# A change to a kernel

A Trainium2 kernel in raw Bass. Each change is traced through the code before it is run; then its result is given, and at the end why.

## The inputs

From the reference program:

~~~python
kernel_name = 'mk_decoder_preln_d4_seqx_r8_79fb5a'
~~~

The reference program's inputs, by name, type and shape:

~~~text
x: float32 [32, 128, 128]
ctx_1024: float32 [32, 128, 128]
fside_Bx16_0: float32 [32, 16]
mask_BxS2_bf1: bool [32, 128]
L0_attn_Wq: float32 [128, 1024]
L0_attn_Wk: float32 [128, 1024]
L0_attn_Wv: float32 [128, 1024]
L0_attn_conv_q_w: float32 [1024, 1, 4]
L0_attn_conv_q_b: float32 [1024]
L0_attn_conv_k_w: float32 [1024, 1, 4]
L0_attn_conv_k_b: float32 [1024]
L0_attn_conv_v_w: float32 [1024, 1, 4]
L0_attn_conv_v_b: float32 [1024]
L0_attn_Wa: float32 [128, 8]
L0_attn_ba: float32 [8]
L0_attn_Wb: float32 [128, 8]
L0_attn_bb: float32 [8]
L0_attn_Wg: float32 [128, 1024]
L0_attn_Wo: float32 [1024, 128]
L0_attn_ln_g: float32 [128]
L0_attn_ln_b: float32 [128]
L0_xattn_Wq: float32 [128, 512]
L0_xattn_Wkv: float32 [128, 1024]
L0_xattn_null_kv: float32 [2, 64]
L0_xattn_ln_q_g: float32 [512]
L0_xattn_ln_q_b: float32 [512]
L0_xattn_ln_out_g: float32 [512]
L0_xattn_ln_out_b: float32 [512]
L0_xattn_Wout: float32 [512, 128]
L0_ffn_gamma: float32 [128]
L0_ffn_beta: float32 [128]
L0_ffn_Wr: float32 [128, 8]
L0_ffn_br: float32 [8]
L0_ffn_W1: float32 [8, 128, 512]
L0_ffn_b1: float32 [8, 512]
L0_ffn_W2: float32 [8, 512, 128]
L0_ffn_b2: float32 [8, 128]
L1_attn_Wi: float32 [384, 128]
L1_attn_conv_w: float32 [192, 1, 4]
L1_attn_conv_b: float32 [192]
L1_attn_Wg: float32 [384, 192]
L1_attn_bg: float32 [384]
L1_attn_forget_base: float32 [192]
L1_attn_Wo: float32 [128, 192]
L1_xattn_Wq: float32 [128, 128]
L1_xattn_bq: float32 [128]
L1_xattn_Wk: float32 [128, 128]
L1_xattn_bk: float32 [128]
L1_xattn_Wv: float32 [128, 128]
L1_xattn_bv: float32 [128]
L1_xattn_Wo: float32 [128, 128]
L1_xattn_bo: float32 [128]
L1_ffn_in_proj_w: float32 [384, 128]
L1_ffn_in_proj_b: float32 [384]
L1_ffn_out_w: float32 [128, 128]
L1_ffn_out_b: float32 [128]
L1_ffn_ln1_g: float32 [128]
L1_ffn_ln1_b: float32 [128]
L1_ffn_router_w: float32 [8, 128]
L1_ffn_router_b: float32 [8]
L1_ffn_w1: float32 [8, 128, 128]
L1_ffn_b1: float32 [8, 128]
L1_ffn_w2: float32 [8, 128, 128]
L1_ffn_b2: float32 [8, 128]
L1_ffn_ln2_g: float32 [128]
L1_ffn_ln2_b: float32 [128]
L2_attn_Wq: float32 [128, 128]
L2_attn_Wk: float32 [128, 128]
L2_attn_Wv: float32 [128, 128]
L2_attn_Wo: float32 [128, 128]
L2_xattn_ln1_w: float32 [128]
L2_xattn_ln1_b: float32 [128]
L2_xattn_ln2_w: float32 [128]
L2_xattn_ln2_b: float32 [128]
L2_xattn_Wq: float32 [128, 1024]
L2_xattn_Wkv: float32 [128, 2048]
L2_xattn_Wout: float32 [1024, 128]
L2_ffn_weight: float32 [128, 128]
L2_ffn_bias: float32 [128]
L3_attn_Wq: float32 [128, 128]
L3_attn_bq: float32 [128]
L3_attn_Wk: float32 [128, 128]
L3_attn_bk: float32 [128]
L3_attn_Wv: float32 [128, 128]
L3_attn_bv: float32 [128]
L3_attn_Wo: float32 [128, 128]
L3_attn_bo: float32 [128]
L3_xattn_Wq: float32 [128, 128]
L3_xattn_Wkv: float32 [128, 256]
L3_ffn_Wr: float32 [128, 8]
L3_ffn_W1: float32 [8, 128, 512]
L3_ffn_b1: float32 [8, 512]
L3_ffn_W2: float32 [8, 512, 128]
L3_ffn_b2: float32 [8, 128]
L3_ffn_fw1: float32 [128, 512]
L3_ffn_fb1: float32 [512]
L3_ffn_fw2: float32 [512, 128]
L3_ffn_fb2: float32 [128]
~~~

## The kernel

This version passes the check below. Parts that the changes do not touch are left out, as marked.

~~~python
from contextlib import ExitStack
import numpy as np
import concourse.bass as bass
from concourse import mybir
F32 = mybir.dt.float32
BF16 = mybir.dt.bfloat16
U8 = mybir.dt.uint8
U32 = mybir.dt.uint32
ALU = mybir.AluOpType
ACT = mybir.ActivationFunctionType
AX_X = mybir.AxisListType.X
ds = bass.ds
P = 128
NB = 32
QUAD = 4
NQ = NB // QUAD
QT = QUAD * P
H16 = 16
HD = 8
UNITS = 16
# ... lines 21 to 31 left out
        sb = core.sb
# ... lines 33 to 57 left out
def transpose_quad(pe, core, out, src):
    for t in range(QUAD):
        last = pe.transpose(out[:, t * P:(t + 1) * P], src(t), core.ident[:, :])
    return last
class Attend:
    def __init__(self, core, ctx, name, nk, dv, scale, q, k, v, out):
        self.nk, self.dv, self.scale = nk, dv, scale
        self.q, self.k, self.v, self.out = q, k, v, out
        self.maxes = core.sb(ctx, name + "_maxes", [P, 2, 4])
        self.probs = core.sb(ctx, name + "_probs", [P, 3, 4 * nk])
        self.probs_t = core.sb(ctx, name + "_probs_t", [P, 2, 4 * P])
        self.rz = core.sb(ctx, name + "_rz", [P, 2, 4])
        self.score_banks = [core.ps[:, 0, :], core.ps[:, 1, :]]
        self.turn_banks = [core.ps[:, 2, :], core.ps[:, 3, :]]
        self.out_banks = [core.ps[:, 4, :], core.ps[:, 5, :]]
ATTEND_SEMS = "scores_ready max_ready centered probs_ready turned turned_copied attended z_ready head_out"
# ... lines 74 to 102 left out
def attend_vector(dve, it, core, a, s):
    nk, w = a.nk, a.dv + 1
    def center(n):
        dve.wait_ge(s["scores_ready"], it * UNITS + n + 1)
        sc = a.score_banks[n % 2][:, 0:4 * nk].rearrange("p (h k) -> p h k", h=4)
        dve.tensor_reduce(a.maxes[:, n % 2, :], sc, AX_X, ALU.max).then_inc(s["max_ready"], 1)
        dve.wait_ge(s["max_ready"], it * UNITS + n + 1)
        dve.wait_ge(s["turned"], it * UNITS + max(n - 2, 0))
        dve.tensor_tensor(a.probs[:, n % 3, :].rearrange("p (h k) -> p h k", h=4), sc,
                          a.maxes[:, n % 2, :].unsqueeze(2).broadcast_to([P, 4, nk]),
                          ALU.subtract).then_inc(s["centered"], 1)
    def normalise(n):
        dve.wait_ge(s["attended"], it * UNITS + n + 1)
        o = a.out_banks[n % 2][:, 0:4 * w].rearrange("p (h e) -> p h e", h=4)
        dve.reciprocal(a.rz[:, n % 2, :], o[:, :, a.dv]).then_inc(s["z_ready"], 1)
        dve.wait_ge(s["z_ready"], it * UNITS + n + 1)
        dve.tensor_tensor(a.out(n), o[:, :, 0:a.dv],
                          a.rz[:, n % 2, :].unsqueeze(2).broadcast_to([P, 4, a.dv]),
                          ALU.mult).then_inc(s["head_out"], 1)
    for n in range(UNITS + 5):
        if n < UNITS:
            center(n)
        if n >= 5:
            normalise(n - 5)
def attend_scalar(act, it, core, a, s):
    def exps(n):
        act.wait_ge(s["centered"], it * UNITS + n + 1)
        act.activation(a.probs[:, n % 3, :], a.probs[:, n % 3, :], ACT.Exp, scale=a.scale).then_inc(s["probs_ready"], 1)
    def copy(n):
        act.wait_ge(s["turned"], it * UNITS + n + 1)
        act.wait_ge(s["attended"], it * UNITS + max(n - 1, 0))
        act.activation(a.probs_t[0:a.nk, n % 2, :], a.turn_banks[n % 2][0:a.nk, :], ACT.Copy)\
           .then_inc(s["turned_copied"], 1)
    for n in range(UNITS + 2):
        if n < UNITS:
            exps(n)
        if n >= 2:
            copy(n - 2)
def pad_heads(w):
    c = w.shape[0]
    z = np.zeros((c, 4, 4, 32), w.dtype)
    z[:, :, :, :HD] = w.reshape(c, 4, 4, HD).transpose(0, 2, 1, 3)
    return z.reshape(c, 512)
# ... lines 146 to 156 left out
        self.parts, self.at, self.width = [], {}, 0
    def add(self, name, a):
        a = np.asarray(a)
        z = np.zeros((P, a.shape[1]), np.float32)
        z[:a.shape[0]] = a
        self.at[name] = (self.width, a.shape[0], a.shape[1])
        self.width += a.shape[1]
        self.parts.append(z)
    def array(self):
        return np.ascontiguousarray(np.concatenate(self.parts, axis=1))
class Narrow:
    def __init__(self, core, ctx, name, nk, q, kt, mask=None, mask_rows=0):
        sb = core.sb
        self.nk, self.q, self.kt, self.mask = nk, q, kt, mask
        self.mask_rows = mask_rows
        self.keys = sb(ctx, name + "_keys", [P, 2, H16, nk])
        self.values = sb(ctx, name + "_values", [nk, UNITS, 4 * (32 + HD)])
        self.negmax = sb(ctx, name + "_negmax", [P, 3, 4])
        self.sums = sb(ctx, name + "_sums", [P, 3, 4])
        self.rz = sb(ctx, name + "_rz", [P, 3, 4])
        self.probs = sb(ctx, name + "_probs", [P, 3, 4 * nk])
        self.probs_t = sb(ctx, name + "_probs_t", [P, 2, 4 * P])
        self.score_banks = [core.ps[:, b, :] for b in range(3)]
        self.turn_banks = [core.ps[:, b, :] for b in (3, 4)]
        self.out_bank = core.ps[:, 5, :]
    def value_slots(self):
        return self.values[:, :, :].rearrange("p n (g e) -> p n g e", g=4)[:, :, :, 0:HD]
NARROW_SEMS = ("keys_wide scores_ready max_ready exp_ready rz_ready probs_ready turned turned_copied attended "
               "out_copied")
def narrow_gpsimd(pool, it, core, a, s, keys_ready, per_quad, hmask):
    pool.wait_ge(keys_ready, it * per_quad + per_quad)
    for t in range(QUAD):
        pool.wait_ge(s["scores_ready"], it * UNITS + 4 * max(t - 1, 0))
        pool.tensor_tensor(a.keys[:, t % 2, :, :], a.kt(t).unsqueeze(1).broadcast_to([P, H16, a.nk]),
                           hmask.unsqueeze(2).broadcast_to([P, H16, a.nk]), ALU.mult).then_inc(s["keys_wide"], 1)
# ... lines 192 to 198 left out
        last = pe.matmul(a.score_banks[n % 3][:, 0:4 * nk], a.q(t),
                         a.keys[:, t % 2, 4 * j:4 * j + 4, :].rearrange("p h k -> p (h k)"),
                         start=True, stop=a.mask is None)
# ... lines 202 to 228 left out
def narrow_vector(dve, it, core, a, s):
    def maxes(n):
        dve.wait_ge(s["scores_ready"], it * UNITS + n + 1)
        sc = a.score_banks[n % 3][:, 0:4 * a.nk].rearrange("p (h k) -> p h k", h=4)
        dve.tensor_reduce(a.negmax[:, n % 3, :], sc, AX_X, ALU.max, negate=True).then_inc(s["max_ready"], 1)
    def normalise(n):
        dve.wait_ge(s["exp_ready"], (it * UNITS + n + 1) * 4)
        dve.reciprocal(a.rz[:, n % 3, :], a.sums[:, n % 3, :]).then_inc(s["rz_ready"], 1)
        dve.wait_ge(s["rz_ready"], it * UNITS + n + 1)
        p = a.probs[:, n % 3, :].rearrange("p (h k) -> p h k", h=4)
        dve.tensor_tensor(p, p, a.rz[:, n % 3, :].unsqueeze(2).broadcast_to([P, 4, a.nk]), ALU.mult)\
           .then_inc(s["probs_ready"], 1)
    for n in range(UNITS + 1):
        if n < UNITS:
            maxes(n)
        if n >= 1:
            normalise(n - 1)
def narrow_scalar(act, it, core, a, s):
    def exps(n):
        act.wait_ge(s["max_ready"], it * UNITS + n + 1)
        act.wait_ge(s["turned"], it * UNITS + max(n - 2, 0))
        for g in range(4):
            act.activation(a.probs[:, n % 3, g * a.nk:(g + 1) * a.nk], a.score_banks[n % 3][:, g * a.nk:(g + 1) * a.nk],
                           ACT.Exp, bias=a.negmax[:, n % 3, g:g + 1], accum_out=a.sums[:, n % 3, g:g + 1])\
               .then_inc(s["exp_ready"], 1)
    def copy(n):
        act.wait_ge(s["turned"], it * UNITS + n + 1)
        act.wait_ge(s["attended"], it * UNITS + max(n - 1, 0))
        act.activation(a.probs_t[0:a.nk, n % 2, :], a.turn_banks[n % 2][0:a.nk, :], ACT.Copy)\
           .then_inc(s["turned_copied"], 1)
    for n in range(UNITS + 2):
        if n < UNITS:
            exps(n)
        if n >= 2:
            copy(n - 2)
def head_mask():
    return (np.arange(P)[:, None] // HD == np.arange(H16)[None, :]).astype(np.float32)
DH = 8
HALF = 4
# ... lines 268 to 294 left out
        sb = lambda name, *shape: core.sb(ctx, name, [P, *shape])
        xn, xt = sb("xn", QUAD, P), sb("xt", QT)
        heads = {nm: sb("heads_" + nm, DH, QT) for nm in "vkqg"}
        z, za, zl = sb("z", QUAD * 16), sb("za", QUAD * 16), sb("zl", QUAD * 16)
# ... lines 299 to 302 left out
        wt = [sb("wt", HALF, P) for _ in range(2)]
# ... lines 304 to 314 left out
        bank = lambda b: core.ps[:, b, :]
        bank4 = lambda b: core.ps[:, b, :].rearrange("p (h t) -> p h t", h=HALF)
        ga, kb, ez, vo = 0, 1, 2, 3
        at = lambda t: slice(t * P, (t + 1) * P)
# ... lines 319 to 552 left out
                        dve.tensor_tensor(x, x, bank(7)[:, 0:P], ALU.add).then_inc(s["x_done"], 1)
# ... lines 554 to 589 left out
XI = 512
XC = XI // P
XH = 8
# ... lines 593 to 614 left out
        xt = core.sb(ctx, "xt", [P, QT])
# ... lines 616 to 619 left out
        qt = core.sb(ctx, "qt", [P, XC, QT])
# ... lines 621 to 626 left out
        kt = core.sb(ctx, "kt", [P, QUAD, XI])
# ... lines 628 to 630 left out
        ot = core.sb(ctx, "ot", [P, XC, QT])
# ... lines 632 to 803 left out
        sb = core.sb
        self.logits, self.iota = logits, iota
        self.top = sb(ctx, name + "_top", [P, QUAD])
# ... lines 807 to 842 left out
    last = dve.tensor_tensor(out, r.iota.unsqueeze(1).broadcast_to([P, QUAD, NE]),
                             r.idxf[:, :, which:which + 1].broadcast_to([P, QUAD, NE]), ALU.is_equal)
# ... lines 845 to 853 left out
        xt = core.sb(ctx, "xt", [P, QT])
# ... lines 855 to 862 left out
        shift = core.sb(ctx, "shift", [NE, P])
# ... lines 864 to 1018 left out
KW = 4
# ... lines 1020 to 1027 left out
def l1_attn(core, w):
    nc = core.nc
    with ExitStack() as ctx:
# ... lines 1031 to 1033 left out
        xt = core.sb(ctx, "xt", [P, QT])
# ... lines 1035 to 1047 left out
        with nc.Block() as block:
# ... lines 1049 to 1079 left out
            def _(act):
# ... lines 1081 to 1085 left out
                with act.Fori(0, NQ) as it:
                    act.wait_ge(s["turned"], it + 1)
                    act.activation(xt[:, :], pt, ACT.Copy).then_inc(s["xt_ready"], 1)
                    for c in range(2):
                        act.wait_ge(s["gu_proj"], it * 4 + c + 1)
                        act.activation(u[:, c, :], banks[2 + c], ACT.Identity, scale=w("cw")[:, c * KW + KW - 1:c * KW + KW],
                                       bias=w("cb")[:, c:c + 1]).then_inc(s["tap0"], 1)
# ... lines 1093 to 1095 left out
                    for c in range(4):
                        act.wait_ge(s["fg_proj"], it * 4 + c + 1)
                        act.activation((tf if c < 2 else ti)[:, c % 2, :], banks[4 + c], ACT.Tanh, scale=0.5,
                                       bias=half_bg[:, c:c + 1]).then_inc(s["tanh_done"], 1)
                    act.wait_ge(s["tanh_done"], it * 4 + 4)
                    for c in range(2):
                        act.activation(alpha[:, c, :], tf[:, c, :], ACT.Exp, scale=decay[:, c:c + 1],
                                       bias=decay[:, c:c + 1]).then_inc(s["alpha_done"], 1)
# ... lines 1104 to 1165 left out
def l1_xattn(core, w):
    nc = core.nc
    with ExitStack() as ctx:
# ... lines 1169 to 1171 left out
        xt = core.sb(ctx, "xt", [P, QT])
# ... lines 1173 to 1177 left out
        qt = core.sb(ctx, "qt", [P, QT])
        kt = core.sb(ctx, "kt", [P, QT])
        ot = core.sb(ctx, "ot", [P, QT])
        n = Norm(core, ctx, "n", None, lambda t: xn[:, t, :])
        at = lambda t: slice(t * P, (t + 1) * P)
        a = Narrow(core, ctx, "a", P, q=lambda t: qt[:, at(t)], kt=lambda t: kt[:, at(t)],
                   mask=(ones3[:, :], lambda t: mask_row[:, at(t)]), mask_rows=3)
        scale = 1.0 / float(np.sqrt(HD))
        pa, pb = core.ps[:, 6, :], core.ps[:, 7, :]
# ... lines 1187 to 1258 left out
def l1_ffn_weights(p, i):
    wq, wk, wv = np.split(i["L1_ffn_in_proj_w"], 3)
# ... lines 1261 to 1282 left out
def l1_ffn(core, w):
    nc = core.nc
    pa, pb = core.ps[:, 6, :], core.ps[:, 7, :]
    with ExitStack() as ctx:
# ... lines 1287 to 1323 left out
        with ExitStack() as ctx2:
# ... lines 1325 to 1327 left out
            qt = core.sb(ctx2, "qt", [P, QT])
            kt = core.sb(ctx2, "kt", [P, QT])
# ... lines 1330 to 1334 left out
            scale = 1.0 / float(np.sqrt(HD))
# ... lines 1336 to 1385 left out
        ot = core.sb(ctx, "ot", [P, QT])
# ... lines 1387 to 1403 left out
        with nc.Block() as block:
            @block.gpsimd
            def _(pool):
                with pool.Fori(0, NQ) as it:
                    pool.wait_ge(s["attn_out"], it)
                    pool.tensor_copy(ot[:, :], ot_all[:, ds(it * QUAD, QUAD), :].rearrange("c b p -> c (b p)"))\
                        .then_inc(s["ot_ready"], 1)
# ... lines 1411 to 1413 left out
            def _(pe):
                with pe.Fori(0, NQ) as it:
                    pe.wait_ge(s["ot_ready"], it + 1)
# ... lines 1417 to 1470 left out
            def _(dve):
                with dve.Fori(0, NQ) as it:
# ... lines 1473 to 1485 left out
                    dve.tensor_tensor(hot[:, :, :], r.iota.unsqueeze(1).broadcast_to([P, QUAD, NE]),
                                      chosen[:, :].unsqueeze(2).broadcast_to([P, QUAD, NE]), ALU.is_equal).then_inc(s["hot"], 1)
# ... lines 1488 to 1508 left out
                    dve.tensor_tensor(x, x, out[:, :, :], ALU.add).then_inc(s["x_done"], 1)
        phase_end(core, s)
RATIO = min(8, max(1, P // 64))
NPOOL = P // RATIO
# ... lines 1513 to 1520 stand in the diff
    p.add("same", (group[:, None] == group[None, :]).astype(np.float32))
    pool = np.zeros((P, NKC), np.float32)
    pool[np.arange(P), group] = 1.0
    p.add("pool", pool)
    p.add("before", np.tril(np.ones((P, P), np.float32), -1))
    p.add("iota", rows(np.arange(NHH, dtype=np.float32)))
def l2_attn(core, w):
    nc = core.nc
# ... lines 1529 to 1542 stand in the diff
        wt = core.sb(ctx, "wt", [P, P])
# ... lines 1544 to 1558 stand in the diff
        ent = core.sb(ctx, "ent", [P, QUAD, 4])
        imp = core.sb(ctx, "imp", [P, 4, QUAD])
        wide = core.sb(ctx, "wide", [P, QUAD, P])
        gt = core.sb(ctx, "gt", [P, QUAD, P])
# ... lines 1563 to 1584 stand in the diff
            @block.sync
            def _(sp):
                core.prefetch(sp)
            @block.gpsimd
# ... lines 1589 to 1596 stand in the diff
                    pe.wait_ge(s["normed"], it * QUAD + QUAD)
                    transpose_quad(pe, core, pa, lambda t: xn[:, t, :]).then_inc(s["xt_turned"], 1)
                    pe.wait_ge(s["xt_ready"], it + 1)
                    pe.wait_ge(s["x_done"], it)
                    for b in range(2):
                        for t in (2 * b, 2 * b + 1):
# ... lines 1603 to 1627 stand in the diff
                        t, j = m // 4, m % 4
                        for g in range(4):
# ... lines 1630 to 1671 stand in the diff
                    for b in range(2):
                        act.wait_ge(s["kv_proj"], it * 2 + b + 1)
# ... lines 1674 to 1786 stand in the diff
                    dve.wait_ge(s["f_ent"], it * UNITS + UNITS)
                    dve.tensor_reduce(imp[:, 0, :], ent[:, :, :], AX_X, ALU.add).then_inc(s["imp_a"], 1)
                    dve.wait_ge(s["f_rz"], it + 1)
                    dve.tensor_reduce(imp[:, 1, :], zrec[:, :, :], AX_X, ALU.add).then_inc(s["imp_a"], 1)
                    dve.wait_ge(s["imp_a"], it * 2 + 2)
                    dve.wait_ge(s["f_colsum"], it * UNITS + UNITS)
# ... lines 1793 to 1798 left out
                    mine = imp[:, 3, :].unsqueeze(2).broadcast_to([P, QUAD, P])
                    dve.tensor_tensor(wide[:, :, :], core.ones.unsqueeze(1).broadcast_to([P, QUAD, P]), mine, ALU.mult)\
# ... lines 1801 to 1806 left out
                    dve.tensor_tensor(eq[:, :, :], eq[:, :, :], w("before").unsqueeze(1).broadcast_to([P, QUAD, P]),
# ... lines 1808 to 1811 left out
                    dve.wait_ge(s["cmp_sum"], it + 1)
                    dve.tensor_reduce(rank[:, :], gt[:, :, :], AX_X, ALU.add).then_inc(s["rank_ready"], 1)
                    dve.wait_ge(s["rank_ready"], it + 1)
# ... lines 1815 to 1825 stand in the diff
D64 = 64
NCH = H16 * D64 // P
def l2_xattn_weights(p, i):
    def halves(w):
        return w.reshape(P, 2, NCH, D64).transpose(0, 2, 1, 3).reshape(P, H16 * D64)
    p.add("wq", halves(i["L2_xattn_Wq"]))
    p.add("wk", halves(i["L2_xattn_Wkv"][:, :H16 * D64]))
    p.add("wv", i["L2_xattn_Wkv"][:, H16 * D64:])
    p.add("wout", chunks(i["L2_xattn_Wout"], NCH))
    fs = i["fside_Bx16_0"].T.reshape(2, 1, NCH, NB)
    p.add("fs", np.broadcast_to(fs, (2, D64, NCH, NB)).reshape(P, NCH * NB))
    for name in ("ln1_w", "ln1_b", "ln2_w", "ln2_b"):
        p.add(name, i["L2_xattn_" + name][:, None])
def l2_xattn(core, w):
    nc = core.nc
    with ExitStack() as ctx:
        s = Sems(core, ctx, "l2x", "stats moments veps rstd normed stats2 moments2 veps2 rstd2 normed2 "
                 "stats3 moments3 veps3 rstd3 normed3 xt_turned xt_ready c_turned ct_ready "
                 "q_proj q_act q_vec k_proj k_ready v_proj v_ready o_turned ot_ready out_proj x_done fs_ready ctx_loaded " + ATTEND_SEMS)
# ... lines 1845 to 1848 left out
        xt = core.sb(ctx, "xt", [P, QT])
        ct = core.sb(ctx, "ct", [P, QT])
        qt = core.sb(ctx, "qt", [P, NCH, QT])
        kt = core.sb(ctx, "kt", [P, NCH, QT])
        v = core.sb(ctx, "v", [P, QUAD, H16, D64 + 1])
        o = core.sb(ctx, "o", [P, QUAD, H16 * D64])
        ot = core.sb(ctx, "ot", [P, NCH, QT])
        fs1 = core.sb(ctx, "fs1", [P, NCH, NB])
        fs = w("fs").rearrange("p (c b) -> p c b", c=NCH)
# ... lines 1858 to 1863 left out
        a = Attend(core, ctx, "a", P, D64, float(D64) ** -0.5,
                   q=lambda u, g: head_rows(qt, u, g),
# ... lines 1866 to 1868 left out
        pa, pb, po = core.ps[:, 6, :], core.ps[:, 7, :], core.ps[:, 0, :]
        pab = [pa, pb]
        with nc.Block() as block:
# ... lines 1872 to 1882 left out
            def _(pe):
                with pe.Fori(0, NQ) as it:
# ... lines 1885 to 1887 left out
                    pe.wait_ge(s["ot_ready"], it * NCH)
# ... lines 1889 to 1891 left out
                    for c in range(NCH):
                        pe.wait_ge(s["k_ready"], it * NCH + c)
                        pe.matmul(pa, w("wk")[:, c * P:(c + 1) * P], ct[:, :], start=True, stop=True).then_inc(s["k_proj"], 1)
# ... lines 1895 to 1899 left out
                        pe.matmul(pb, w("wq")[:, c * P:(c + 1) * P], xt[:, :], start=True, stop=True).then_inc(s["q_proj"], 1)
                    pe.wait_ge(s["k_ready"], it * NCH + NCH)
# ... lines 1902 to 1908 left out
                    pe.wait_ge(s["x_done"], it)
                    attend_tensor(pe, it, core, a, s)
                    pe.wait_ge(s["head_out"], it * UNITS + UNITS)
                    for c in range(NCH):
                        pe.wait_ge(s["ot_ready"], it * NCH + max(c - 1, 0))
                        transpose_quad(pe, core, pab[c % 2], lambda t: o[:, t, c * P:(c + 1) * P]).then_inc(s["o_turned"], 1)
                    pe.wait_ge(s["ot_ready"], it * NCH + NCH)
# ... lines 1916 to 1919 left out
                    last.then_inc(s["out_proj"], 1)
            @block.scalar
            def _(act):
                act.wait_ge(s["fs_ready"], 1)
                with act.Fori(0, NQ) as it:
                    act.wait_ge(s["c_turned"], it + 1)
                    act.activation(ct[:, :], pa, ACT.Identity, scale=w("ln1_w"), bias=w("ln1_b")).then_inc(s["ct_ready"], 1)
                    act.wait_ge(s["xt_turned"], it + 1)
                    act.activation(xt[:, :], pb, ACT.Identity, scale=w("ln2_w"), bias=w("ln2_b")).then_inc(s["xt_ready"], 1)
                    for c in range(0, NCH, 2):
                        act.wait_ge(s["q_proj"], it * NCH + c + 1)
                        for t in range(QUAD):
                            last = act.activation(qt[:, c, t * P:(t + 1) * P], pb[:, t * P:(t + 1) * P], ACT.Identity,
                                                  scale=fs1[:, c, ds(it * QUAD + t, 1)], bias=fs[:, c, ds(it * QUAD + t, 1)])
# ... lines 1934 to 1958 left out
                        dve.tensor_copy(kt[:, c, :], pa).then_inc(s["k_ready"], 1)
# ... lines 1960 to 1975 left out
def l2_ffn(core, w):
    nc = core.nc
    with ExitStack() as ctx:
# ... lines 1979 to 1987 left out
        wq = core.sb(ctx, "wq", [P, P])
# ... lines 1989 to 1993 left out
        pa, pb, pw = core.ps[:, 6, :], core.ps[:, 7, :], core.ps[:, 5, :]
# ... lines 1995 to 2063 left out
                        dve.tensor_tensor(y[:, t, :], y[:, t, :], w("bias"), ALU.add).then_inc(s["biased"], 1)
                    dve.wait_ge(s["biased"], it * QUAD + QUAD)
                    x = core.x[:, ds(it * QUAD, QUAD), :]
                    dve.tensor_tensor(x, x, y[:, :, :], ALU.add).then_inc(s["x_done"], 1)
# ... lines 2068 to 2082 left out
def l3_attn(core, w):
    nc = core.nc
    pa, pb = core.ps[:, 6, :], core.ps[:, 7, :]
    NU = 4
    PAIRS = NQ // 2
    with ExitStack() as ctx:
# ... lines 2089 to 2092 left out
        with ExitStack() as ctx1:
            s = Sems(core, ctx1, "l3n", "stats moments veps rstd normed turned xt_ready stored v_proj v_ready")
            xn = core.sb(ctx1, "xn", [P, QUAD, P])
            xt = core.sb(ctx1, "xt", [P, QT])
# ... lines 2097 to 2133 left out
        with ExitStack() as ctx2:
# ... lines 2135 to 2137 left out
            wq = core.sb(ctx2, "wq", [P, P])
            wk = core.sb(ctx2, "wk", [P, P])
# ... lines 2140 to 2158 left out
                        pool.tensor_copy(wq[:, :], w("wq")[:, ds(u * P, P)]).then_inc(s["w_ready"], 1)
                        pool.tensor_copy(wk[:, :], w("wk")[:, ds(u * P, P)]).then_inc(s["w_ready"], 1)
# ... lines 2161 to 2288 left out
        ot = core.sb(ctx, "ot", [P, QT])
# ... lines 2290 to 2328 left out
        xt = core.sb(ctx, "xt", [P, QT])
        ct = core.sb(ctx, "ct", [P, QT])
        qt = core.sb(ctx, "qt", [P, QT])
        kt = core.sb(ctx, "kt", [P, QT])
        ot = core.sb(ctx, "ot", [P, QT])
        n = Norm(core, ctx, "n", None, lambda t: xn[:, t, :])
        at = lambda t: slice(t * P, (t + 1) * P)
        a = Narrow(core, ctx, "a", P, q=lambda t: qt[:, at(t)], kt=lambda t: kt[:, at(t)])
        scale = float(HD) ** -0.5
        pa, pb = core.ps[:, 6, :], core.ps[:, 7, :]
# ... lines 2339 to 2389 left out
                    dve.tensor_copy(kt[:, :], pb).then_inc(s["k_ready"], 1)
# ... lines 2391 to 2430 left out
            xt = core.sb(ctx1, "xt", [P, QT])
# ... lines 2432 to 2519 left out
        xt = core.sb(ctx, "xt", [P, QT])
# ... lines 2521 to 2620 left out
def decoder(nc, x_dram, ctx_dram, mask_dram, fside_dram, const_dram, weight_drams, out, layouts, phases):
    with ExitStack() as ctx:
        core = Core()
        core.nc = nc
        core.sb = lambda c, name, shape, dt=F32: c.enter_context(nc.sbuf_tensor(f"{name}_{nc.next_id()}", shape, dt))
        core.x = core.sb(ctx, "x", [P, NB, P])
        core.ctx_t = core.sb(ctx, "ctx_t", [P, NB * P])
        consts = core.sb(ctx, "consts", [P, const_dram.shape[1]])
        core.ident = consts[:, 0:P]
        core.ones = consts[:, P:2 * P]
        core.minus_half = consts[:, 2 * P:2 * P + 64]
        core.eps = consts[:, 2 * P + 64:3 * P]
        core.half = consts[:, 3 * P:4 * P]
        core.mask, core.fside, core.ctx_dram = mask_dram, fside_dram, ctx_dram
        core.ps = ctx.enter_context(nc.psum_tensor("banks", [P, 8, 512], F32))
# ... lines 2636 to 2640 left out
        core.loads = loads
# ... lines 2642 to 2717 left out
~~~

## The check

Each version is built for the chip and then run in the instruction-level simulator with its race detector on. The run must end, and the outputs must be finite and agree with the reference within bounds. A version can fail by a data race, a semaphore race, a deadlock, NaN or inf, wrong values, a read of memory that it has not written, or a refusal by the build. The simulator fills memory that was never written with NaN and refuses most reads of bytes that still belong to an earlier tile.

## Change 1, to the kernel above

~~~diff
--- before.py
+++ after.py
@@ -1513,8 +1513,9 @@
 NHH = min(128, int(P * 0.1))
 NKC = NPOOL + NHH
 def l2_attn_weights(p, i):
-    p.add("wq", pad_heads(i["L2_attn_Wq"]))
-    p.add("wk", pad_heads(i["L2_attn_Wk"]))
+    p.add("wq", i["L2_attn_Wq"])
+    p.add("wk", i["L2_attn_Wk"])
+    p.add("hmask", head_mask())
     p.add("wkv", np.concatenate([i["L2_attn_Wk"], i["L2_attn_Wv"]], axis=1))
     p.add("wo", i["L2_attn_Wo"])
     group = np.arange(P) // RATIO
@@ -1529,14 +1530,14 @@
     with ExitStack() as ctx:
         s = Sems(core, ctx, "l2a", "stats moments veps rstd normed xt_turned xt_ready q_proj q_ready k_proj k_ready "
                  "kv_proj kv_ready sq_ready ss_ready norm_ready norm_turned norm_max wt_exp wt_rz wt_ready wt_turned w_ready "
-                 "pair_done pair_eps pair_rz wn_ready kw_ready kpad_ready "
-                 "f_scores f_max f_centered f_exp f_sum f_log f_u f_p f_colsum f_ent f_rz "
+                 "pair_done pair_eps pair_rz wn_ready kw_ready "
+                 "f_wide f_scores f_max f_sum f_log f_shift f_u f_p f_colsum f_ent f_rz "
                  "imp_a imp_b imp_ready imp_wide imp_turned cmp_gt cmp_eq cmp_lt cmp_sum rank_ready sel_ready "
-                 "kc_proj kc_ready vc_proj vc_ready o_turned ot_ready out_proj x_done " + ATTEND_SEMS)
+                 "kc_proj kc_ready vc_proj vc_ready out_proj x_done zeroed " + NARROW_SEMS)
         xn = core.sb(ctx, "xn", [P, QUAD, P])
         xt = core.sb(ctx, "xt", [P, QT])
-        qt = core.sb(ctx, "qt", [P, 4, QT])
-        kt = core.sb(ctx, "kt", [P, 4, QT])
+        qt = core.sb(ctx, "qt", [P, QT])
+        kt = core.sb(ctx, "kt", [P, QT])
         kv = core.sb(ctx, "kv", [P, QUAD, 2, P])
         sq = core.sb(ctx, "sq", [P, QUAD, 2, P])
         norm = core.sb(ctx, "norm", [P, P])
@@ -1544,15 +1545,15 @@
         wtz = core.sb(ctx, "wtz", [P, 3])
         wgt = core.sb(ctx, "wgt", [P, P])
         pair = core.sb(ctx, "pair", [P, P])
-        kpad = core.sb(ctx, "kpad", [P, QUAD, 4, 4, 32])
-        kwpad = core.sb(ctx, "kwpad", [P, QUAD, 4, 4, 32])
+        kw = core.sb(ctx, "kw", [P, QUAD, P])
         vw = core.sb(ctx, "vw", [P, QUAD, P])
-        t_buf = core.sb(ctx, "t_buf", [P, 3, 4 * P])
-        e_buf = core.sb(ctx, "e_buf", [P, 2, 4 * P])
-        u_buf = core.sb(ctx, "u_buf", [P, 2, 4 * P])
+        f_keys = core.sb(ctx, "f_keys", [P, 2, H16, P])
+        junk = core.sb(ctx, "junk", [P, 4 * P])
+        u_buf = core.sb(ctx, "u_buf", [P, 3, 4 * P])
         p_buf = core.sb(ctx, "p_buf", [P, 2, 4 * P])
-        junk = core.sb(ctx, "junk", [P, 2, 4 * P])
-        fmax = core.sb(ctx, "fmax", [P, 2, 4])
+        prod = core.sb(ctx, "prod", [P, 2, 4 * P])
+        fmax = core.sb(ctx, "fmax", [P, 4, 4])
+        shift = core.sb(ctx, "shift", [P, 4, 4])
         zsum = core.sb(ctx, "zsum", [P, QUAD, 16])
         zlog = core.sb(ctx, "zlog", [P, QUAD, 16])
         zrec = core.sb(ctx, "zrec", [P, QUAD, 16])
@@ -1563,22 +1564,17 @@
         eq = core.sb(ctx, "eq", [P, QUAD, P])
         rank = core.sb(ctx, "rank", [P, QUAD])
         sel = core.sb(ctx, "sel", [P, QUAD, NKC])
-        ktc = core.sb(ctx, "ktc", [P, 4, QUAD, NKC])
-        vc = core.sb(ctx, "vc", [NKC, QUAD, H16, HD + 1])
-        o = core.sb(ctx, "o", [P, QUAD, P])
+        ktc = core.sb(ctx, "ktc", [P, QUAD, NKC])
         ot = core.sb(ctx, "ot", [P, QT])
         n = Norm(core, ctx, "n", None, lambda t: xn[:, t, :])
         SC = 1.0 / float(np.sqrt(HD))
         LOGMIN = float(np.log(np.float32(1e-8)))
-        a = Attend(core, ctx, "a", NKC, HD, SC,
-                   q=lambda u, g: qt[32 * (u % 4):32 * (u % 4) + HD, g, (u // 4) * P:(u // 4 + 1) * P],
-                   k=lambda u, g: ktc[32 * (u % 4):32 * (u % 4) + HD, g, u // 4, :],
-                   v=lambda u, g: vc[:, u // 4, 4 * (u % 4) + g, :],
-                   out=lambda u: o[:, u // 4, 32 * (u % 4):32 * (u % 4) + 32].rearrange("p (h e) -> p h e", h=4))
+        at = lambda t: slice(t * P, (t + 1) * P)
+        a = Narrow(core, ctx, "a", NKC, q=lambda t: qt[:, at(t)], kt=lambda t: ktc[:, t, :])
         pa, pb, pw = core.ps[:, 6, :], core.ps[:, 7, :], core.ps[:, 5, :]
         kv_banks = [core.ps[:, 3, :], core.ps[:, 4, :]]
         pcol = core.ps[:, 2, 0:QUAD]
-        fs = [core.ps[:, 0, :], core.ps[:, 1, :]]
+        fs = [core.ps[:, b, :] for b in (0, 1, 3, 4)]
         def heads(m):
             return m.rearrange("p (h k) -> p h k", h=4)
         with nc.Block() as block:
@@ -1589,8 +1585,12 @@
             def _(pool):
                 with pool.Fori(0, NQ) as it:
                     norm_gpsimd(pool, it, core, n, s["moments"], s["veps"], s["rstd"])
-                    pool.wait_ge(s["ss_ready"], it + 1)
-                    pool.tensor_tensor(norm[:, :], norm[:, :], core.half, ALU.pow).then_inc(s["norm_ready"], 1)
+                    pool.wait_ge(s["k_ready"], it + 1)
+                    for t in range(QUAD):
+                        pool.wait_ge(s["f_scores"], it * UNITS + 4 * max(t - 1, 0))
+                        pool.tensor_tensor(f_keys[:, t % 2, :, :], kt[:, at(t)].unsqueeze(1).broadcast_to([P, H16, P]),
+                                           w("hmask").unsqueeze(2).broadcast_to([P, H16, P]), ALU.mult).then_inc(s["f_wide"], 1)
+                    narrow_gpsimd(pool, it, core, a, s, s["kc_ready"], 1, w("hmask"))
             @block.tensor
             def _(pe):
                 with pe.Fori(0, NQ) as it:
@@ -1603,25 +1603,19 @@
                             last = pe.matmul(kv_banks[b][:, (t % 2) * 2 * P:(t % 2 + 1) * 2 * P], xt[:, t * P:(t + 1) * P],
                                              w("wkv"), start=True, stop=True)
                         last.then_inc(s["kv_proj"], 1)
-                    for g in range(4):
-                        pe.wait_ge(s["q_ready"], it * 4 + g)
-                        pe.matmul(pa, w("wq")[:, g * P:(g + 1) * P], xt[:, :], start=True, stop=True).then_inc(s["q_proj"], 1)
-                        pe.wait_ge(s["k_ready"], it * 4 + g)
-                        pe.matmul(pb, w("wk")[:, g * P:(g + 1) * P], xt[:, :], start=True, stop=True).then_inc(s["k_proj"], 1)
-                    pe.wait_ge(s["norm_ready"], it + 1)
-                    pe.transpose(pw[:, 0:P], norm[:, :], core.ident).then_inc(s["norm_turned"], 1)
-                    pe.wait_ge(s["wt_ready"], it + 1)
-                    pe.transpose(pw[:, P:2 * P], wt[:, :], core.ident).then_inc(s["wt_turned"], 1)
-                    pe.wait_ge(s["w_ready"], it + 1)
-                    pe.matmul(pw[:, 2 * P:3 * P], w("same"), wgt[:, :], start=True, stop=True).then_inc(s["pair_done"], 1)
-                    pe.wait_ge(s["q_ready"], it * 4 + 4)
-                    pe.wait_ge(s["k_ready"], it * 4 + 4)
+                    pe.matmul(pa, w("wq"), xt[:, :], start=True, stop=True).then_inc(s["q_proj"], 1)
+                    pe.matmul(pb, w("wk"), xt[:, :], start=True, stop=True).then_inc(s["k_proj"], 1)
+                    pe.wait_ge(s["q_ready"], it + 1)
                     def first_scores(m):
-                        pe.wait_ge(s["f_centered"], it * UNITS + max(m - 1, 0))
+                        pe.wait_ge(s["f_u"], it * UNITS + max(m - 3, 0))
                         t, j = m // 4, m % 4
-                        for g in range(4):
-                            last = pe.matmul(fs[m % 2][:, g * P:(g + 1) * P], qt[32 * j:32 * j + HD, g, t * P:(t + 1) * P],
-                                             kt[32 * j:32 * j + HD, g, t * P:(t + 1) * P], start=True, stop=True)
+                        if j == 0:
+                            pe.wait_ge(s["f_wide"], it * QUAD + t + 1)
+                            if t == 0:
+                                pe.wait_ge(s["sq_ready"], it * 2 + 2)
+                        last = pe.matmul(fs[m % 4], qt[:, at(t)],
+                                         f_keys[:, t % 2, 4 * j:4 * j + 4, :].rearrange("p h k -> p (h k)"),
+                                         start=True, stop=True)
                         last.then_inc(s["f_scores"], 1)
                     def column_sums(m):
                         pe.wait_ge(s["f_p"], it * UNITS + m + 1)
@@ -1630,42 +1624,45 @@
                             last = pe.matmul(pcol[:, t:t + 1], p_buf[:, m % 2, g * P:(g + 1) * P], core.ones[:, 0:1],
                                              start=(j + g == 0), stop=(j + g == 6))
                         last.then_inc(s["f_colsum"], 1)
-                    for m in range(UNITS + 3):
+                    def pooling_weights(m):
+                        if m == 1:
+                            pe.wait_ge(s["norm_ready"], it + 1)
+                            pe.transpose(pw[:, 0:P], norm[:, :], core.ident).then_inc(s["norm_turned"], 1)
+                        if m == 7:
+                            pe.wait_ge(s["wt_ready"], it + 1)
+                            pe.transpose(pw[:, P:2 * P], wt[:, :], core.ident).then_inc(s["wt_turned"], 1)
+                        if m == 10:
+                            pe.wait_ge(s["w_ready"], it + 1)
+                            pe.matmul(pw[:, 2 * P:3 * P], w("same"), wgt[:, :], start=True, stop=True).then_inc(s["pair_done"], 1)
+                    for m in range(UNITS + 4):
                         if m < UNITS:
                             first_scores(m)
-                        if m >= 3:
-                            column_sums(m - 3)
+                        pooling_weights(m)
+                        if m >= 4:
+                            column_sums(m - 4)
                     pe.wait_ge(s["imp_wide"], it + 1)
                     transpose_quad(pe, core, pa, lambda t: wide[:, t, :]).then_inc(s["imp_turned"], 1)
-                    pe.wait_ge(s["kw_ready"], it * QUAD + QUAD)
-                    pe.wait_ge(s["kpad_ready"], it * QUAD + QUAD)
+                    pe.wait_ge(s["kw_ready"], it * 2 * QUAD + 2 * QUAD)
                     pe.wait_ge(s["sel_ready"], it + 1)
                     for t in range(QUAD):
-                        bank = kv_banks[t % 2]
-                        pe.wait_ge(s["kc_ready"], it * QUAD + max(t - 1, 0))
-                        for g in range(4):
-                            out = bank[:, g * NKC:(g + 1) * NKC]
-                            pe.matmul(out, kwpad[:, t, g, :, :].rearrange("p j d -> p (j d)"), w("pool"),
-                                      start=True, stop=False)
-                            last = pe.matmul(out, kpad[:, t, g, :, :].rearrange("p j d -> p (j d)"), sel[:, t, :],
-                                             start=False, stop=True)
-                        last.then_inc(s["kc_proj"], 1)
-                    for t in range(QUAD):
-                        pe.matmul(pb[0:NKC, t * P:(t + 1) * P], w("pool"), vw[:, t, :], start=True, stop=False)
-                        last = pe.matmul(pb[0:NKC, t * P:(t + 1) * P], sel[:, t, :], kv[:, t, 1, :], start=False, stop=True)
+                        out = kv_banks[0][:, t * NKC:(t + 1) * NKC]
+                        pe.matmul(out, kw[:, t, :], w("pool"), start=True, stop=False)
+                        last = pe.matmul(out, kv[:, t, 0, :], sel[:, t, :], start=False, stop=True)
+                    last.then_inc(s["kc_proj"], 1)
+                    for t in range(QUAD):
+                        pe.matmul(pb[0:NKC, at(t)], w("pool"), vw[:, t, :], start=True, stop=False)
+                        last = pe.matmul(pb[0:NKC, at(t)], sel[:, t, :], kv[:, t, 1, :], start=False, stop=True)
                     last.then_inc(s["vc_proj"], 1)
-                    pe.wait_ge(s["kc_ready"], it * QUAD + QUAD)
+                    pe.wait_ge(s["kc_ready"], it + 1)
                     pe.wait_ge(s["vc_ready"], it + 1)
-                    attend_tensor(pe, it, core, a, s)
-                    pe.wait_ge(s["head_out"], it * UNITS + UNITS)
-                    transpose_quad(pe, core, pa, lambda t: o[:, t, :]).then_inc(s["o_turned"], 1)
-                    pe.wait_ge(s["ot_ready"], it + 1)
-                    for t in range(QUAD):
-                        last = pe.matmul(pb[:, t * P:(t + 1) * P], ot[:, t * P:(t + 1) * P], w("wo"), start=True, stop=True)
+                    narrow_tensor(pe, it, core, a, s)
+                    pe.wait_ge(s["out_copied"], it + 1)
+                    for t in range(QUAD):
+                        last = pe.matmul(pb[:, at(t)], ot[:, at(t)], w("wo"), start=True, stop=True)
                     last.then_inc(s["out_proj"], 1)
             @block.scalar
             def _(act):
-                act.preload_act_table_set("natural_log_exp_and_others")
+                act.wait_ge(s["zeroed"], 1)
                 with act.Fori(0, NQ) as it:
                     act.wait_ge(s["xt_turned"], it + 1)
                     act.activation(xt[:, :], pa, ACT.Copy).then_inc(s["xt_ready"], 1)
@@ -1674,113 +1671,110 @@
                         src = kv_banks[b].rearrange("p (t m c) -> p t m c", t=2, m=2)
                         act.activation(kv[:, 2 * b:2 * b + 2, :, :], src, ACT.Copy).then_inc(s["kv_ready"], 1)
                         act.activation(sq[:, 2 * b:2 * b + 2, :, :], src, ACT.Square).then_inc(s["sq_ready"], 1)
-                    for g in range(4):
-                        act.wait_ge(s["q_proj"], it * 4 + g + 1)
-                        act.activation(qt[:, g, :], pa, ACT.Copy).then_inc(s["q_ready"], 1)
-                    act.wait_ge(s["norm_max"], it + 1)
-                    act.activation(wt[:, :], pw[:, 0:P], ACT.Exp, bias=wtz[:, 0:1], accum_out=wtz[:, 1:2]).then_inc(s["wt_exp"], 1)
-                    act.wait_ge(s["wt_turned"], it + 1)
-                    act.activation(wgt[:, :], pw[:, P:2 * P], ACT.Copy).then_inc(s["w_ready"], 1)
+                    act.wait_ge(s["q_proj"], it + 1)
+                    act.activation(qt[:, :], pa, ACT.Copy, scale=SC).then_inc(s["q_ready"], 1)
+                    act.wait_ge(s["ss_ready"], it + 1)
+                    act.activation(norm[:, :], norm[:, :], ACT.Sqrt).then_inc(s["norm_ready"], 1)
+                    act.preload_act_table_set("natural_log_exp_and_others")
                     def exp1(m):
-                        act.wait_ge(s["f_centered"], it * UNITS + m + 1)
-                        act.wait_ge(s["f_sum"], it * UNITS + max(m - 1, 0))
-                        act.activation(e_buf[:, m % 2, :], t_buf[:, m % 3, :], ACT.Exp, scale=SC).then_inc(s["f_exp"], 1)
+                        act.wait_ge(s["f_max"], it * UNITS + m + 1)
+                        act.wait_ge(s["f_rz"], it)
+                        for g in range(4):
+                            c = 4 * (m % 4) + g
+                            act.activation(junk[:, g * P:(g + 1) * P], fs[m % 4][:, g * P:(g + 1) * P], ACT.Exp,
+                                           bias=fmax[:, m % 4, g:g + 1], accum_out=zsum[:, m // 4, c:c + 1])\
+                               .then_inc(s["f_sum"], 1)
                     def log(m):
-                        act.wait_ge(s["f_sum"], it * UNITS + m + 1)
+                        act.wait_ge(s["f_sum"], (it * UNITS + m + 1) * 4)
                         act.activation(zlog[:, m // 4, 4 * (m % 4):4 * (m % 4) + 4],
                                        zsum[:, m // 4, 4 * (m % 4):4 * (m % 4) + 4], ACT.Ln).then_inc(s["f_log"], 1)
                     def exp2(m):
                         act.wait_ge(s["f_u"], it * UNITS + m + 1)
                         act.wait_ge(s["f_colsum"], it * UNITS + max(m - 1, 0))
                         act.wait_ge(s["f_ent"], it * UNITS + max(m - 1, 0))
-                        act.activation(p_buf[:, m % 2, :], u_buf[:, m % 2, :], ACT.Exp).then_inc(s["f_p"], 1)
+                        act.activation(p_buf[:, m % 2, :], u_buf[:, m % 3, :], ACT.Exp).then_inc(s["f_p"], 1)
                     for m in range(UNITS + 2):
                         if m < UNITS:
                             exp1(m)
-                        if 1 <= m <= UNITS:
-                            log(m - 1)
+                            log(m)
+                        if m == 4:
+                            act.wait_ge(s["norm_max"], it + 1)
+                            act.activation(wt[:, :], pw[:, 0:P], ACT.Exp, bias=wtz[:, 0:1], accum_out=wtz[:, 1:2])\
+                               .then_inc(s["wt_exp"], 1)
+                        if m == 8:
+                            act.wait_ge(s["wt_turned"], it + 1)
+                            act.activation(wgt[:, :], pw[:, P:2 * P], ACT.Copy).then_inc(s["w_ready"], 1)
                         if m >= 2:
                             exp2(m - 2)
                     act.wait_ge(s["vc_proj"], it + 1)
-                    act.activation(vc[:, :, :, 0:HD], pb[0:NKC, :].rearrange("p (t h e) -> p t h e", t=QUAD, h=H16), ACT.Copy)\
+                    act.activation(a.value_slots(), pb[0:NKC, :].rearrange("p (n g e) -> p n g e", n=UNITS, g=4), ACT.Copy)\
                        .then_inc(s["vc_ready"], 1)
-                    attend_scalar(act, it, core, a, s)
-                    act.wait_ge(s["o_turned"], it + 1)
-                    act.activation(ot[:, :], pa, ACT.Copy).then_inc(s["ot_ready"], 1)
+                    narrow_scalar(act, it, core, a, s)
+                    act.wait_ge(s["attended"], it * UNITS + UNITS)
+                    act.wait_ge(s["out_proj"], it)
+                    act.activation(ot[:, :], a.out_bank, ACT.Copy).then_inc(s["out_copied"], 1)
             @block.vector
             def _(dve):
-                dve.memset(vc[:, :, :, HD:HD + 1], 1.0)
-                dve.memset(kpad[:, :, :, :, :], 0.0)
-                dve.memset(kwpad[:, :, :, :, :], 0.0)
                 dve.memset(sel[:, :, :], 0.0)
+                dve.memset(a.values[:, :, :], 0.0).then_inc(s["zeroed"], 1)
                 with dve.Fori(0, NQ) as it:
                     n.src = lambda t: core.x[:, it * QUAD + t, :]
                     norm_vector(dve, it, core, n, s["stats"], s["moments"], s["rstd"], s["normed"])
-                    for g in range(4):
-                        dve.wait_ge(s["k_proj"], it * 4 + g + 1)
-                        dve.tensor_copy(kt[:, g, :], pb).then_inc(s["k_ready"], 1)
+                    dve.wait_ge(s["k_proj"], it + 1)
+                    dve.tensor_copy(kt[:, :], pb).then_inc(s["k_ready"], 1)
                     dve.wait_ge(s["sq_ready"], it * 2 + 2)
                     dve.tensor_reduce(norm[:, :].rearrange("p (t m h) -> p t m h", t=QUAD, m=2),
                                       sq[:, :, :, :].rearrange("p t m (h d) -> p t m h d", d=HD), AX_X, ALU.add)\
                        .then_inc(s["ss_ready"], 1)
-                    dve.wait_ge(s["norm_turned"], it + 1)
-                    dve.tensor_reduce(wtz[:, 0:1], pw[:, 0:P], AX_X, ALU.max, negate=True).then_inc(s["norm_max"], 1)
-                    for t in range(QUAD):
-                        dve.wait_ge(s["kv_ready"], it * 2 + 2)
-                        dve.tensor_copy(kpad[:, t, :, :, 0:HD].rearrange("p g j d -> p j g d"),
-                                        kv[:, t, 0, :].rearrange("p (j g d) -> p j g d", j=4, g=4)).then_inc(s["kpad_ready"], 1)
-                    dve.wait_ge(s["wt_exp"], it + 1)
-                    dve.reciprocal(wtz[:, 2:3], wtz[:, 1:2]).then_inc(s["wt_rz"], 1)
-                    dve.wait_ge(s["wt_rz"], it + 1)
-                    dve.tensor_scalar(wt[:, :], wt[:, :], wtz[:, 2:3], None, ALU.mult).then_inc(s["wt_ready"], 1)
-                    dve.wait_ge(s["pair_done"], it + 1)
-                    dve.tensor_scalar(pair[:, :], pw[:, 2 * P:3 * P], 1e-8, None, ALU.add).then_inc(s["pair_eps"], 1)
-                    dve.wait_ge(s["pair_eps"], it + 1)
-                    dve.reciprocal(pair[:, :], pair[:, :]).then_inc(s["pair_rz"], 1)
-                    dve.wait_ge(s["pair_rz"], it + 1)
-                    dve.tensor_tensor(wgt[:, :], wgt[:, :], pair[:, :], ALU.mult).then_inc(s["wn_ready"], 1)
-                    dve.wait_ge(s["wn_ready"], it + 1)
-                    by_head = wgt[:, :].rearrange("p (t m h) -> p t m h", t=QUAD, m=2)
-                    for t in range(QUAD):
-                        dve.tensor_tensor(kwpad[:, t, :, :, 0:HD].rearrange("p g j d -> p j g d"),
-                                          kv[:, t, 0, :].rearrange("p (j g d) -> p j g d", j=4, g=4),
-                                          by_head[:, t, 0, :].rearrange("p (j g) -> p j g", j=4).unsqueeze(3)
-                                          .broadcast_to([P, 4, 4, HD]), ALU.mult).then_inc(s["kw_ready"], 1)
-                    for t in range(QUAD):
-                        dve.tensor_tensor(vw[:, t, :].rearrange("p (h d) -> p h d", h=H16),
-                                          kv[:, t, 1, :].rearrange("p (h d) -> p h d", h=H16),
-                                          by_head[:, t, 1, :].unsqueeze(2).broadcast_to([P, H16, HD]), ALU.mult)
-                    def center(m):
+                    def top(m):
                         dve.wait_ge(s["f_scores"], it * UNITS + m + 1)
-                        dve.tensor_reduce(fmax[:, m % 2, :], heads(fs[m % 2]), AX_X, ALU.max).then_inc(s["f_max"], 1)
-                        dve.wait_ge(s["f_max"], it * UNITS + m + 1)
-                        dve.tensor_tensor(heads(t_buf[:, m % 3, :]), heads(fs[m % 2]),
-                                          fmax[:, m % 2, :].unsqueeze(2).broadcast_to([P, 4, P]), ALU.subtract)\
-                           .then_inc(s["f_centered"], 1)
-                    def sums(m):
-                        z = zsum[:, m // 4, 4 * (m % 4):4 * (m % 4) + 4]
-                        dve.wait_ge(s["f_exp"], it * UNITS + m + 1)
-                        dve.tensor_reduce(z, heads(e_buf[:, m % 2, :]), AX_X, ALU.add).then_inc(s["f_sum"], 1)
+                        dve.tensor_reduce(fmax[:, m % 4, :], heads(fs[m % 4]), AX_X, ALU.max, negate=True)\
+                           .then_inc(s["f_max"], 1)
                     def logp(m):
                         zl = zlog[:, m // 4, 4 * (m % 4):4 * (m % 4) + 4]
-                        dve.wait_ge(s["f_ent"], it * UNITS + max(m - 1, 0))
                         dve.wait_ge(s["f_log"], it * UNITS + m + 1)
-                        dve.scalar_tensor_tensor(heads(u_buf[:, m % 2, :]), heads(t_buf[:, m % 3, :]), SC,
-                                                 zl.unsqueeze(2).broadcast_to([P, 4, P]), ALU.mult, ALU.subtract)\
+                        dve.tensor_tensor(shift[:, m % 4, :], fmax[:, m % 4, :], zl, ALU.subtract).then_inc(s["f_shift"], 1)
+                        dve.wait_ge(s["f_shift"], it * UNITS + m + 1)
+                        dve.wait_ge(s["f_ent"], it * UNITS + max(m - 2, 0))
+                        dve.tensor_tensor(heads(u_buf[:, m % 3, :]), heads(fs[m % 4]),
+                                          shift[:, m % 4, :].unsqueeze(2).broadcast_to([P, 4, P]), ALU.add)\
                            .then_inc(s["f_u"], 1)
                     def entropy(m):
+                        dve.wait_ge(s["f_p"], it * UNITS + m + 1)
                         dve.wait_ge(s["f_ent"], it * UNITS + max(m - 1, 0))
-                        dve.wait_ge(s["f_p"], it * UNITS + m + 1)
-                        dve.scalar_tensor_tensor(junk[:, m % 2, :], u_buf[:, m % 2, :], LOGMIN, p_buf[:, m % 2, :],
+                        dve.scalar_tensor_tensor(prod[:, m % 2, :], u_buf[:, m % 3, :], LOGMIN, p_buf[:, m % 2, :],
                                                  ALU.max, ALU.mult, accum_out=ent[:, m // 4, m % 4:m % 4 + 1])\
                            .then_inc(s["f_ent"], 1)
+                    def pooling_weights(m):
+                        if m == 3:
+                            dve.wait_ge(s["norm_turned"], it + 1)
+                            dve.tensor_reduce(wtz[:, 0:1], pw[:, 0:P], AX_X, ALU.max, negate=True).then_inc(s["norm_max"], 1)
+                        if m == 6:
+                            dve.wait_ge(s["wt_exp"], it + 1)
+                            dve.reciprocal(wtz[:, 2:3], wtz[:, 1:2]).then_inc(s["wt_rz"], 1)
+                            dve.wait_ge(s["wt_rz"], it + 1)
+                            dve.tensor_scalar(wt[:, :], wt[:, :], wtz[:, 2:3], None, ALU.mult).then_inc(s["wt_ready"], 1)
+                        if m == 12:
+                            dve.wait_ge(s["pair_done"], it + 1)
+                            dve.tensor_scalar(pair[:, :], pw[:, 2 * P:3 * P], 1e-8, None, ALU.add).then_inc(s["pair_eps"], 1)
+                            dve.wait_ge(s["pair_eps"], it + 1)
+                            dve.reciprocal(pair[:, :], pair[:, :]).then_inc(s["pair_rz"], 1)
+                            dve.wait_ge(s["pair_rz"], it + 1)
+                            dve.tensor_tensor(wgt[:, :], wgt[:, :], pair[:, :], ALU.mult).then_inc(s["wn_ready"], 1)
+                            dve.wait_ge(s["wn_ready"], it + 1)
+                            by_head = wgt[:, :].rearrange("p (t m h) -> p t m h", t=QUAD, m=2)
+                            for t in range(QUAD):
+                                for k, out in enumerate((kw, vw)):
+                                    dve.tensor_tensor(out[:, t, :].rearrange("p (h d) -> p h d", h=H16),
+                                                      kv[:, t, k, :].rearrange("p (h d) -> p h d", h=H16),
+                                                      by_head[:, t, k, :].unsqueeze(2).broadcast_to([P, H16, HD]), ALU.mult)\
+                                       .then_inc(s["kw_ready"], 1)
                     for m in range(UNITS + 3):
                         if m < UNITS:
-                            center(m)
+                            top(m)
+                        pooling_weights(m)
                         if 1 <= m <= UNITS:
-                            sums(m - 1)
-                        if 2 <= m <= UNITS + 1:
-                            logp(m - 2)
+                            logp(m - 1)
                         if m >= 3:
                             entropy(m - 3)
                     dve.reciprocal(zrec[:, :, :], zsum[:, :, :]).then_inc(s["f_rz"], 1)
@@ -1815,11 +1809,10 @@
                     dve.tensor_tensor(sel[:, :, NPOOL:NKC], w("iota").unsqueeze(1).broadcast_to([P, QUAD, NHH]),
                                       rank[:, :].unsqueeze(2).broadcast_to([P, QUAD, NHH]), ALU.is_equal)\
                        .then_inc(s["sel_ready"], 1)
-                    for t in range(QUAD):
-                        dve.wait_ge(s["kc_proj"], it * QUAD + t + 1)
-                        dve.tensor_copy(ktc[:, :, t, :], kv_banks[t % 2][:, 0:4 * NKC].rearrange("p (g k) -> p g k", g=4))\
-                           .then_inc(s["kc_ready"], 1)
-                    attend_vector(dve, it, core, a, s)
+                    dve.wait_ge(s["kc_proj"], it + 1)
+                    dve.tensor_copy(ktc[:, :, :], kv_banks[0][:, 0:QUAD * NKC].rearrange("p (t k) -> p t k", t=QUAD))\
+                       .then_inc(s["kc_ready"], 1)
+                    narrow_vector(dve, it, core, a, s)
                     dve.wait_ge(s["out_proj"], it + 1)
                     add_quad(dve, core, it, pb).then_inc(s["x_done"], 1)
         phase_end(core, s)
~~~

### Trace

1. Hunks in order.
 - Weights: "wq" and "wk" go from padded 512 columns to 128, and "hmask" [128,16] is added.
 - Semaphores: f_centered, f_exp, kpad_ready, o_turned and ot_ready go; f_wide, f_shift, zeroed and NARROW_SEMS come.
 - Buffers: qt and kt become [P,QT]; kpad, kwpad, t_buf, e_buf, vc and o go; kw, f_keys, prod, shift, 3-slot u_buf and 4-slot fmax come. Narrow replaces Attend, and fs covers banks 0, 1, 3, 4.
 - Pool: the pow goes; f_keys expansion and narrow_gpsimd come.
 - PE: one q and one k matmul, scores against f_keys, pooling work inside the loop, kc in bank 3.
 - Scalar: Sqrt, a later preload, fused exp sums.
 - Vector: top/logp/entropy, pooling steps at m = 3, 6, 12, then narrow_vector.

2. Shapes. RATIO = 2, NPOOL = 64, NHH = 12, NKC = 76. kc fills 4*76 = 304 of 512 columns. `pb[0:NKC, :]` as (n g e) is 16*4*8 = 512, and value_slots is [76,16,4,8]. Unit n = 4t+j and head 4j+g give the order t, head, e, which is the order vc had. The bytes of a 40-wide group beyond its first 8 come from `dve.memset(a.values[:, :, :], 0.0)`. Scalar waits `zeroed` >= 1 before overwriting slots, and PE sees both through vc_ready. No unwritten byte remains.

3. Space. f_keys takes 16 KiB, a.keys 9.5 KiB, values 10 KiB. Against these go kpad and kwpad (8 KiB each), 6 KiB each from qt and kt, 6 from t_buf, 4 from e_buf, and more. The phase shrinks.

4. Do kv_banks collide with fs[2] and fs[3], banks 3 and 4? Scalar's Copy then Square read them. PE's first_scores(0) waits `sq_ready` >= it*2+2. The Trainium skill calls the ScalarE queue strict FIFO, and the second Square follows both Copies. Scores(2) and (3) come later on PE. Closed.

5. Reuse of an fs bank: scores(4) writes bank 0 after f_u >= 1, set by logp(0). That followed f_log(0), which followed all four f_sum increments of exp1(0), which followed f_max(0). So Vector's maximum, Scalar's exps and Vector's add are serial on the bank; scores(15) waits f_u >= 12, unit 11, the same bank. In the next trip PE has already waited out_copied, behind every narrow read of banks 0 to 4. No collision.

6. Bank 5 holds pw and later out_bank. PE writes columns 0:128 at m=1. Vector reads (norm_max), then Scalar reads after norm_max, then wt_exp, wt_ready, and PE's second write at m=7. Scalar's copy gives w_ready before PE's write at m=10; Vector reads after pair_done. Narrow's use follows sel_ready, a later Vector instruction. The next trip's m=1 follows out_copied. Bank 2's pcol is read before sel_ready too, ahead of score unit 2.

7. Does the interleaving deadlock? Trip 0:
 - PE runs scores 0..3 freely. At m=1 it needs norm_ready, from sq_ready, ss_ready, Sqrt; none needs a score.
 - Vector m=0 does top(0); Scalar m=0 exp1(0), log(0); Vector m=1 logp(0), so f_u = 1.
 - Vector m=3 needs norm_turned (PE m=1), then entropy(0) needs f_p = 1, from Scalar m=2 on f_u = 1.
 - PE m=4: scores(4) has f_u >= 1, column_sums(0) has f_p >= 1. Scalar m=4 needs f_max 5 and norm_max (Vector m=3); exp2(2) needs f_u 3, f_colsum 1, f_ent 1, all available.
 - PE m=7 needs wt_ready: Vector m=6, whose top(6) needs scores(6) (f_u >= 3) and wt_exp from Scalar m=4. Scalar m=8 needs wt_turned from PE m=7 and f_max 9, from scores(8).
 - PE m=10 needs w_ready from Scalar m=8; Vector m=12 needs pair_done from PE m=10.
 - Tail: column_sums(15) at m=19 needs f_p 16, Scalar m=17; entropy(15) is Vector m=18.
 Every wait points to an earlier round or an earlier place in the same round.

8. SBUF slots.
 - u_buf %3: logp(m) waits f_ent >= m-2, so entropy(m-3) is done, and with it exp2(m-3).
 - p_buf %2: exp2(m) waits f_colsum and f_ent at m-1, covering unit m-2.
 - prod %2: entropy(m) waits f_ent m-1.
 - fmax and shift %4: top(m) follows scores(m), which waited f_u for unit m-4.
 - junk has one slot: log(m) waits all four sums on Scalar before exp1(m+1).
 - zsum: exp1 waits `f_rz` >= it, so last trip's reciprocal has read it.
 - shift is read behind its own f_shift wait. All closed.

9. f_keys %2: Pool at t=2 waits f_scores 4, t=3 waits 8. In trip 1, t=0 and t=1 wait 16. PE waits f_wide it*4+t+1. kt is rewritten by Vector after k_proj of the next trip, behind PE's f_wide wait. All operands are SBUF, legal for Pool.

10. Removed waits: kv_ready is no longer waited on by Vector. Its kv reads at m=12 follow its own sq_ready >= 2 wait, with the FIFO order of step 4. kw and vw both raise kw_ready: 8 a trip, matching `it * 2 * QUAD + 2 * QUAD`. vw, which had no increment of its own, is now counted.

11. pa and pb: q goes into pa after xt_ready; imp_turned follows q_ready; the next trip's transpose follows sel_ready, after Vector's comparisons. pb's k is copied before k_ready, which f_wide implies before vc_proj. The last pb read is add_quad, guarded by the `x_done` wait at the trip's start.

12. Arithmetic. qt carries SC, so both score passes are scaled once. fmax is negated; shift = -max - ln z; u = score + shift, which is log p. hmask zeroes other heads' channels, so the 128-row contraction is the head product. Sqrt equals the old pow if `core.half` holds 0.5; its fill is left out. The row choice depends on importance, whose rounding changes slightly; a near tie could flip, though nothing printed shows one.

13. Tables: Sqrt precedes the preload of the exp/ln set each trip. The Trainium skill says the compiler back end puts a load before every activation that needs one, so Sqrt is not left with the wrong set.

14. narrow_tensor's waits are left out. Its printed peers get kc_ready once a trip with per_quad 1, out_copied once a trip, and keys_wide four times. ot's rewrite waits out_proj >= it.

15. Nothing found fails on any schedule. The riskiest new access is the score write into banks 3 and 4 over kv, closed by `pe.wait_ge(s["sq_ready"], it * 2 + 2)`. The remaining doubt is unseen narrow_tensor lines at nk = 76 and rank ties. The forecast is a pass.

Verdict before the run: it passes the check (chance of passing: 83 in 100).

### Result

The version passed the check.

## Why change 1 passed

A near version deadlocked:

~~~text
DeadlockException: Deadlock detected!
simulate(): machine quiescent with 27 timeline(s) still parked — deadlock:
  Core 0: DVE waits for an instruction of its own.
  The program has branches, so an instruction said to be still to come may never run.
  Core 0: DVE is stuck at I-8184 (TensorTensor, kernel.py:1739): l2a_f_ent (Sem169) is 0 and must be >= 1. DVE I-8187 (TensorScalarPtr, kernel.py:1745) would add 1, but comes 2 instructions after this wait, on the same engine; 15 more instructions would add to it.
  Core 0: ACT is stuck at I-7730 (EventSemaphore, just before kernel.py:1684): l2a_f_max (Sem162) is 4 and must be >= 5. DVE I-8155 (Ten
~~~

From that version to this one:

~~~diff
--- before.py
+++ after.py
@@ -1550,5 +1550,5 @@
         f_keys = core.sb(ctx, "f_keys", [P, 2, H16, P])
         junk = core.sb(ctx, "junk", [P, 4 * P])
-        u_buf = core.sb(ctx, "u_buf", [P, 2, 4 * P])
+        u_buf = core.sb(ctx, "u_buf", [P, 3, 4 * P])
         p_buf = core.sb(ctx, "p_buf", [P, 2, 4 * P])
         prod = core.sb(ctx, "prod", [P, 2, 4 * P])
@@ -1693,5 +1693,5 @@
                         act.wait_ge(s["f_colsum"], it * UNITS + max(m - 1, 0))
                         act.wait_ge(s["f_ent"], it * UNITS + max(m - 1, 0))
-                        act.activation(p_buf[:, m % 2, :], u_buf[:, m % 2, :], ACT.Exp).then_inc(s["f_p"], 1)
+                        act.activation(p_buf[:, m % 2, :], u_buf[:, m % 3, :], ACT.Exp).then_inc(s["f_p"], 1)
                     for m in range(UNITS + 2):
                         if m < UNITS:
@@ -1736,6 +1736,6 @@
                         dve.tensor_tensor(shift[:, m % 4, :], fmax[:, m % 4, :], zl, ALU.subtract).then_inc(s["f_shift"], 1)
                         dve.wait_ge(s["f_shift"], it * UNITS + m + 1)
-                        dve.wait_ge(s["f_ent"], it * UNITS + max(m - 1, 0))
-                        dve.tensor_tensor(heads(u_buf[:, m % 2, :]), heads(fs[m % 4]),
+                        dve.wait_ge(s["f_ent"], it * UNITS + max(m - 2, 0))
+                        dve.tensor_tensor(heads(u_buf[:, m % 3, :]), heads(fs[m % 4]),
                                           shift[:, m % 4, :].unsqueeze(2).broadcast_to([P, 4, P]), ALU.add)\
                            .then_inc(s["f_u"], 1)
@@ -1743,5 +1743,5 @@
                         dve.wait_ge(s["f_p"], it * UNITS + m + 1)
                         dve.wait_ge(s["f_ent"], it * UNITS + max(m - 1, 0))
-                        dve.scalar_tensor_tensor(prod[:, m % 2, :], u_buf[:, m % 2, :], LOGMIN, p_buf[:, m % 2, :],
+                        dve.scalar_tensor_tensor(prod[:, m % 2, :], u_buf[:, m % 3, :], LOGMIN, p_buf[:, m % 2, :],
                                                  ALU.max, ALU.mult, accum_out=ent[:, m // 4, m % 4:m % 4 + 1])\
                            .then_inc(s["f_ent"], 1)
~~~

The place most easily broken is the Vector loop's own order. Round m runs `top(m)`, then `logp(m - 1)`, then `entropy(m - 3)`. When logp(n) is reached in round n+1, the last entropy issued on that queue is n-3, so f_ent can be at most n-2.

The passing line `dve.wait_ge(s["f_ent"], it * UNITS + max(m - 2, 0))` asks for exactly that count. `u_buf` with three slots makes it sufficient: unit n reuses the slot of unit n-3, which entropy(n-3) has finished reading.

With two slots the slot belonged to unit n-2, so the wait had to be `max(m - 1, 0)`. For n=2 in round 3 that is f_ent >= 1, while entropy(0) stands behind it on the same engine. The message shows this: I-8184 needs f_ent 1 with value 0, and I-8187 would add 1 but "comes 2 instructions after this wait, on the same engine". f_max is 4 because top(0) to top(3) ran; Scalar's wait for 5 is a consequence.

The rule comes from the code and the message: a wait cannot be met by an increment issued later on the same in-order queue.

The trace in hindsight. The forecast was right. Steps 7 and 8 decided it. Step 8 has the deciding count, "logp(m) waits f_ent >= m-2, so entropy(m-3) is done", but uses it only for slot reuse. Step 7's rounds never name that wait and cover it by "Every wait points to an earlier round or an earlier place in the same round". Recounted, this holds: logp(3) in round 4 needs f_ent 1, set by entropy(0) in round 3. Step 15 named the score write over kv as the riskiest access instead.

Step 12 rested on the left-out fill of `core.half`, step 14 on the left-out narrow_tensor lines, and step 6 partly on left-out importance lines. The pass settles these doubts, and the rank ties, for the simulator and the test's inputs; a chip was not run.

To carry over. When a software-pipelined loop on one engine has a stage wait for a later stage's semaphore to free a buffer slot, count how many increments that engine has issued before the wait; the slot count must be large enough that the required value is no higher.
